# A change to a kernel

A Trainium2 kernel in raw Bass. Each change is traced through the code before it is run; then its result is given, and at the end why.

## The inputs

The reference program's inputs, by name, type and shape:

~~~text
x: float32 [100000, 32]
src: int32 [25000]
dst: int32 [25000]
edge_type_86: int32 [25000]
L1_gnn_theta: float32 [5]
L2_gnn_weight: float32 [16, 32, 32]
L2_gnn_w_comp: float32 [86, 16]
L2_gnn_self_loop_weight: float32 [32, 32]
L2_gnn_A1_w: float32 [32, 32]
L2_gnn_A1_b: float32 [32]
L2_gnn_A2_w: float32 [32, 32]
L2_gnn_A2_b: float32 [32]
L2_gnn_rel_emb: float32 [86, 32]
~~~

## The kernel

This version passes the check below. Parts that the changes do not touch are left out, as marked.

~~~python
import concourse.bass as bass
from concourse import mybir
from contextlib import ExitStack
N = 100000
E = 25000
D = 32
NREL, NBAS = 86, 16
L1_STEPS, L3_STEPS = 4, 10
ALPHA = 0.1
EPS = 1e-5
P = 128
EC = -(-E // P)
EW = EC * D
NCOL = -(-N // P)
NPAD = P * NCOL
PADNODE = NPAD - 1
FAR = 1.0e6
MAGIC = 12582912.0
PAYLOAD = D + 4 + 4 + 1
LAST_ROWS = E - (P - 1) * EC
DCH = 39
DCHUNKS = 20
DROWS = DCH * DCHUNKS
TAIL_P, TAIL_C = 32, 5
assert P * DROWS + TAIL_P * TAIL_C == N
UNROLL = 4
def build(nc, x, src, dst, etype, theta, w_basis, w_comp, w_self, a1t, a1b, a2t, a2b, rel, out):
    f32, f16, i32 = mybir.dt.float32, mybir.dt.float16, mybir.dt.int32
    ALU, ACT, AX = mybir.AluOpType, mybir.ActivationFunctionType, mybir.AxisListType
    V, S, T, G = nc.vector, nc.scalar, nc.tensor, nc.gpsimd
    rec_dram = nc.dram_tensor("node_records", (NPAD, 4), f32, kind="Internal").ap()
    pay_dram = nc.dram_tensor("payload_by_src", (P * EC, PAYLOAD), f32, kind="Internal").ap()
    u1_dram = nc.dram_tensor("l1_rows", (P * EC, D), f32, kind="Internal").ap()
    x2_dram = nc.dram_tensor("x2_rows", (P * EC, D), f32, kind="Internal").ap()
    h2_dram = nc.dram_tensor("h2_rows", (P * EC, D), f32, kind="Internal").ap()
    u3_dram = nc.dram_tensor("l3_rows", (P * EC, D), f32, kind="Internal").ap()
    ctx = ExitStack()
    with ctx:
        def sb(name, cols, dt=f32, parts=P):
            return ctx.enter_context(nc.sbuf_tensor(name, [parts, cols], dt))
        def sem(name):
            return ctx.enter_context(nc.semaphore(name))
        pay = sb("pay", EC * PAYLOAD)
        mf = sb("mf", 2 * EW + 4 * D)
        xd_t = sb("xd", EW)
        xs_t = sb("xs", EW)
        z_t = sb("z", EW)
        out_t = sb("outs", EW)
        def rows(ap):
            return ap.rearrange("p (c f) -> p c f", f=D)
        PAY = pay[:].rearrange("p (c w) -> p c w", w=PAYLOAD)
        M_f, F_f = mf[:, 0:EW], mf[:, EW:2 * EW]
        M, F = rows(M_f), rows(F_f)
        XY = mf[:].rearrange("p (c w) -> p c w", w=2 * D)
        XD, XS, Z, OUT = rows(xd_t[:]), rows(xs_t[:]), rows(z_t[:]), rows(out_t[:])
        U_f = pay[:, 0:EW]
        U = rows(U_f)
# ... lines 58 to 61 left out
        def col(n):
            return c[n][:, 0:EC]
        icols = {n: sb("i_" + n, EC, i32) for n in ["src", "dst", "et", "rank", "srcX", "dstX", "outD", "outS"]}
        icols["srcS"] = icols["src"]
        icols["l1"] = icols["rank"]
        icols["l3"] = icols["et"]
        iota_c = sb("iota_c", NCOL, f16)
        iota_p = sb("iota_p", P, f16)
        iota_r = sb("iota_r", NREL)
        ident = sb("ident", P)
        ident16 = sb("ident16", P, f16)
        upper = sb("upper", P)
        lower = sb("lower", P)
        wcarry = sb("wcarry", P)
# ... lines 76 to 78 left out
        RC = NBAS + 3 * D
# ... lines 80 to 82 left out
        small = sb("small", 4)
        last_row = sb("last_row", D)
        idle = sb("idle", 3)
# ... lines 86 to 88 left out
        ONEHOT_W = P + NCOL
        def onehot(b):
            o = b * ONEHOT_W
            return h16[:, o:o + P], h16[:, o + P:o + P + NCOL]
# ... lines 93 to 99 left out
        REC = rec_sb.rearrange("p (c w) -> p c w", w=4)
# ... lines 101 to 104 left out
        DW = DCH * D
# ... lines 106 to 108 left out
        dst1 = [mf[:, b * DCH:(b + 1) * DCH] for b in range(2)]
        dst2 = [mf[:, (2 + b) * DCH:(3 + b) * DCH] for b in range(2)]
        dst3 = [mf[:, (4 + b) * DCH:(5 + b) * DCH] for b in range(2)]
        oh = [pay[:, b * NREL:(b + 1) * NREL] for b in range(4)]
        o1 = 4 * NREL
        xyt = [pay[0:2 * D, o1 + b * P:o1 + (b + 1) * P] for b in range(4)]
        o2 = o1 + 4 * P
# ... lines 116 to 124 left out
        ps = [ctx.enter_context(nc.psum_tensor(f"ps{k}", [P, 1024], f32)) for k in range(4)]
        hist = [ps[0], ps[1]]
        R = ps[0]
        LK = [ps[1], ps[2]]
        KR = [LK[b][:, NCOL:NCOL + P] for b in range(2)]
        TP = [ps[3][:, 512 * b:512 * b + 64].bitcast(f16) for b in range(2)]
        MISC = ps[3][:, 768:768 + P]
        CAR = ps[3][:, 768 + P:768 + P + D]
# ... lines 133 to 136 left out
        SEMS = """padded edges_in weights_in pool_filled pool_consts dve_setup dve
# ... lines 138 to 142 left out
            keys_in keys_out carry_in carry_out carry1_in carry1_out carry3_in carry3_out
            u1_ready u1_stored m1_in l1_chain s2_ready s2_stored s_final
            h2src_in x2dst_in l2_oh l2_xin l2_xy l2_tr l2_tc l2_mm l2_cs l2_prod l2_done l2_scored gate_in gate_out
            turn1 turn3 u3_ready u3_stored m3_in l3_chain d_final outs_scattered outd_scattered""".split()
        s = {n: sem(n) for n in SEMS}
        block = ctx.enter_context(nc.Block())
        class Chain:
            def __init__(self, eng, sm, base=0, loop=None, per=0):
                self.eng, self.sm, self.n, self.base, self.loop, self.per = eng, sm, 0, base, loop, per
            def at(self, n):
                v = self.base + n
                return v if self.loop is None else self.loop * self.per + v
            def __call__(self, ins):
                self.n += 1
                ins.then_inc(self.sm, 1)
                self.eng.wait_ge(self.sm, self.at(self.n))
            def many(self, inss):
                for ins in inss:
                    self.n += 1
                    ins.then_inc(self.sm, 1)
                self.eng.wait_ge(self.sm, self.at(self.n))
        def bc(ap, n=D):
            return ap.unsqueeze(2).to_broadcast([ap.shape[0], ap.shape[1], n])
        def bf(ap, n=EC):
            return ap.unsqueeze(1).to_broadcast([ap.shape[0], n, ap.shape[1]])
        @block.sync
        def _(sp):
            for tile, arr in ((icols["src"], src), (icols["dst"], dst), (icols["et"], etype)):
                sp.wait_ge(s["padded"], 1)
                full = P - 16
                sp.dma_start(tile[0:full, :], arr[0:full * EC].rearrange("(p c) -> p c", c=EC)).then_inc(s["edges_in"], 16)
                sp.dma_start(tile[full:P - 1, :],
                             arr[full * EC:(P - 1) * EC].rearrange("(p c) -> p c", c=EC)).then_inc(s["edges_in"], 16)
                sp.dma_start(tile[P - 1:P, 0:LAST_ROWS],
                             arr[(P - 1) * EC:E].rearrange("(p c) -> p c", p=1)).then_inc(s["edges_in"], 16)
            sp.wait_ge(s["dve_setup"], 1)
            sp.dma_start(w_sb[:], w_basis.rearrange("i b o -> i (b o)")).then_inc(s["weights_in"], 16)
            sp.dma_start(rw_sb[:, 0:NBAS], w_comp).then_inc(s["weights_in"], 16)
            sp.dma_start(rw_sb[:, NBAS:NBAS + D], rel).then_inc(s["weights_in"], 16)
            sp.dma_start(rw_sb[:, NBAS + D:NBAS + 2 * D],
                         a1b.unsqueeze(0).to_broadcast([NREL, D])).then_inc(s["weights_in"], 16)
            sp.dma_start(b2_sb[:], a2b.unsqueeze(0).to_broadcast([NREL, D])).then_inc(s["weights_in"], 16)
            sp.dma_start(rxy_sb[0:D, NBAS + D:NBAS + 2 * D], a1t).then_inc(s["weights_in"], 16)
            sp.dma_start(rxy_sb[0:D, NBAS + 2 * D:RC], w_self).then_inc(s["weights_in"], 16)
            sp.dma_start(rxy_sb[D:2 * D, NBAS:NBAS + D], a2t).then_inc(s["weights_in"], 16)
            sp.dma_start(theta_sb[:], theta.unsqueeze(0).to_broadcast([P, L1_STEPS + 1])).then_inc(s["weights_in"], 16)
            sp.wait_ge(s["rec_ready"], 1)
            sp.dma_start(rec_dram.rearrange("(p c) w -> p (c w)", p=P), rec_sb).then_inc(s["rec_stored"], 16)
            sp.wait_ge(s["payload_out"], 16 * EC)
            sp.dma_start(pay[:], pay_dram.rearrange("(p c) w -> p (c w)", p=P)).then_inc(s["payload_in"], 16)
            with sp.Fori(0, L1_STEPS) as i:
                sp.wait_ge(s["u1_ready"], i + 1)
                sp.dma_start(u1_dram.rearrange("(p c) w -> p (c w)", p=P), U_f).then_inc(s["u1_stored"], 16)
            sp.wait_ge(s["s2_ready"], 1)
            sp.dma_start(x2_dram.rearrange("(p c) w -> p (c w)", p=P), xs_t[:]).then_inc(s["s2_stored"], 16)
            sp.dma_start(h2_dram.rearrange("(p c) w -> p (c w)", p=P), F_f).then_inc(s["s2_stored"], 16)
            with sp.Fori(0, L3_STEPS) as i:
                sp.wait_ge(s["u3_ready"], i + 1)
                sp.dma_start(u3_dram.rearrange("(p c) w -> p (c w)", p=P), U_f).then_inc(s["u3_stored"], 16)
        @block.gpsimd
        def _(pool):
            def gather(dest, table, idx, bound, sm):
                for k in range(EC):
                    G.indirect_dma_start(out=dest(k), out_offset=None, in_=table,
                                         in_offset=bass.IndirectOffsetOnAxis(ap=idx[:, k:k + 1], axis=0),
                                         bounds_check=bound, oob_is_err=False).then_inc(sm, 16)
            def scatter(table, source, idx, bound, sm):
                for k in range(EC):
                    G.indirect_dma_start(out=table, out_offset=bass.IndirectOffsetOnAxis(ap=idx[:, k:k + 1], axis=0),
                                         in_=source(k), in_offset=None,
                                         bounds_check=bound, oob_is_err=False).then_inc(sm, 16)
            for k in ("src", "dst"):
                G.memset(icols[k][:], PADNODE)
            G.memset(icols["et"][:], 0).then_inc(s["padded"], 1)
            G.iota(iota_c[:], [[1, NCOL]], base=0, channel_multiplier=0, allow_small_or_imprecise_dtypes=True)
            G.iota(iota_p[:], [[1, P]], base=0, channel_multiplier=0, allow_small_or_imprecise_dtypes=True)
            G.iota(iota_r[:], [[1, NREL]], base=0, channel_multiplier=0, allow_small_or_imprecise_dtypes=True)
            G.iota(col("linear"), [[1, EC]], base=0, channel_multiplier=EC, allow_small_or_imprecise_dtypes=True)
            G.memset(ident[:], 0.0)
            G.memset(upper[:], 1.0)
            G.memset(idle[:], 0.0).then_inc(s["turn1"], 1)
            G.memset(ident16[:], 0.0).then_inc(s["turn3"], 1)
            G.memset(lower[:], 1.0).then_inc(s["pool_filled"], 1)
            pool.wait_ge(s["pool_filled"], 1)
            for t in (ident, ident16):
                G.affine_select(out=t[:], in_=t[:], compare_op=ALU.not_equal, fill=1.0, base=0,
# ... lines 229 to 245 left out
            with pool.Fori(0, L1_STEPS) as i:
                pool.wait_ge(s["u1_stored"], 16 * i + 16)
                pool.wait_ge(s["turn1"], i + 1)
                G.tensor_tensor(idle[:, 0:1], idle[:, 1:2], idle[:, 1:2], ALU.add).then_inc(s["turn1"], 1)
                gather(lambda k: M[:, k, :], u1_dram, icols["l1"], P * EC - 1, s["m1_in"])
            pool.wait_ge(s["s2_stored"], 32)
            gather(lambda k: XD[:, k, :], x2_dram, icols["dstX"], P * EC - 1, s["x2dst_in"])
            pool.wait_ge(s["s_final"], 1)
            gather(lambda k: XY[:, k, 0:D], h2_dram, icols["srcX"], P * EC - 1, s["h2src_in"])
            pool.wait_ge(s["dense_out"], 16 * (DCHUNKS + 1))
            scatter(out, lambda k: OUT[:, k, :], icols["outS"], N - 1, s["outs_scattered"])
            with pool.Fori(0, L3_STEPS) as i:
                pool.wait_ge(s["u3_stored"], 16 * i + 16)
                pool.wait_ge(s["turn3"], i + 1)
                G.tensor_tensor(idle[:, 2:3], idle[:, 1:2], idle[:, 1:2], ALU.add).then_inc(s["turn3"], 1)
                gather(lambda k: M[:, k, :], u3_dram, icols["l3"], P * EC - 1, s["m3_in"])
            pool.wait_ge(s["d_final"], 1)
            scatter(out, lambda k: XD[:, k, :], icols["outD"], N - 1, s["outd_scattered"])
            pool.wait_ge(s["outs_scattered"], 16 * EC)
            pool.wait_ge(s["outd_scattered"], 16 * EC)
        @block.vector
        def _(dve):
            link = Chain(dve, s["dve"])
            def tt(o, a, b, op):
                return V.tensor_tensor(o, a, b, op)
            def ts(o, a, s1, s2, op0, op1=None):
                return V.tensor_scalar(o, a, s1, s2, op0, op1) if op1 is not None else V.tensor_scalar(o, a, s1, None, op0)
            roots = [0]
            def root(o, a):
                roots[0] += 1
                V.tensor_copy(col("sq_in"), a).then_inc(s["root_in"], 1)
                dve.wait_ge(s["root_out"], roots[0])
                link(V.reciprocal(o, col("sq_out")))
            def layernorm(xin, hout, tmp, chain=link):
                chain(V.tensor_reduce(col("st1"), xin, AX.X, ALU.add))
                chain(ts(col("st1"), col("st1"), 1.0 / D, None, ALU.mult))
                chain(tt(tmp, xin, bc(col("st1")), ALU.subtract))
                chain(tt(hout, tmp, tmp, ALU.mult))
                chain(V.tensor_reduce(col("st2"), hout, AX.X, ALU.add))
                chain(ts(col("st2"), col("st2"), 1.0 / D, EPS, ALU.mult, ALU.add))
                root(col("st1"), col("st2"))
                chain(V.scalar_tensor_tensor(out=hout, in0=tmp, scalar=0.0, in1=bc(col("st1")), op0=ALU.max, op1=ALU.mult))
            link(V.memset(xd_t[:], 0.0))
            link(V.memset(xs_t[:], 0.0))
            link(V.memset(z16, 0.0))
# ... lines 291 to 332 left out
            def build_tile(t, b, freed):
                dve.wait_ge(s["tile_free"], freed)
                op_, oc_ = onehot(b)
                V.tensor_scalar(op_, iota_p[:], c["kp0"][:, bass.ds(t, 1)], None, ALU.is_equal)
                V.tensor_copy(key_col[:, b:b + 1], c["kn"][:, bass.ds(t, 1)])
                V.tensor_scalar(oc_, iota_c[:], c["kc0"][:, bass.ds(t, 1)], None, ALU.is_equal).then_inc(s["tile_built"], 1)
# ... lines 339 to 367 left out
            link(V.tensor_copy(icols["l3"][:], PAY[:, :, D + 2]))
            link(V.tensor_copy(icols["dstX"][:], PAY[:, :, D + 4]))
            link(tt(col("tmp"), PAY[:, :, D + 6], col("linear"), ALU.not_equal))
            link(V.tensor_copy(col("score"), icols["dst"][:]))
            link(V.scalar_tensor_tensor(out=icols["outD"][:], in0=col("tmp"), scalar=FAR, in1=col("score"), op0=ALU.mult, op1=ALU.add))
            link(V.tensor_copy(col("dcnt"), PAY[:, :, D + 7]))
            V.memset(small[:, 3:4], 0.0).then_inc(s["payload_ready"], 1)
            link(tt(XD, XD, OUT, ALU.add))
            dve.wait_ge(s["weights_in"], 16 * 9)
            link(V.tensor_reduce(theta_sum[:], theta_sb[:], AX.X, ALU.add))
# ... lines 378 to 380 left out
            def dense_pair(slots, pn, cn, chain, number):
                nb = len(slots)
                w = cn * D
                X = [dx[sl][0:pn, 0:w] for sl in slots]
# ... lines 385 to 414 left out
            PER = 2 * 2 * (3 * 5 + 2 + 2)
# ... lines 416 to 423 left out
            SRC, SEND_S, CNT_S, CNT_D = PAY[:, :, PAYLOAD - 1], PAY[:, :, D], PAY[:, :, D + 1], PAY[:, :, D + 3]
# ... lines 425 to 432 left out
            link(V.tensor_copy(col("scalef"), CNT_S))
            root(col("dis"), col("scalef"))
            seg = [0]
            def segments():
                seg[0] += 1
                kn = col("kn")
                link(V.memset(c["cont"][:], 0.0))
                link(tt(c["cont"][:, 1:EC], kn[:, 1:EC], kn[:, 0:EC - 1], ALU.is_equal))
                link(ts(col("head"), kn, kn[:, 0:1], None, ALU.is_equal))
                V.tensor_copy(small[:, 0:1], kn[:, 0:1]).then_inc(s["keys_in"], 1)
                dve.wait_ge(s["keys_out"], seg[0])
                link(V.scalar_tensor_tensor(out=wcarry[:], in0=MISC, scalar=kn[:, EC - 1:EC], in1=upper[:],
                                            op0=ALU.is_equal, op1=ALU.mult))
            def segment_sums(chain, m, ins, outs, number, tmp):
                chain.many([V.tensor_tensor_scan(Z[:, :, f], col("cont"), m[:, :, f], 0.0, ALU.mult, ALU.add)
                            for f in range(D)])
                V.tensor_copy(last_row[:], Z[:, EC - 1, :]).then_inc(ins, 1)
                dve.wait_ge(outs, number)
                chain(tt(tmp, bf(CAR), bc(col("head")), ALU.mult))
                chain(tt(Z, Z, tmp, ALU.add))
            segments()
            dve.wait_ge(s["dense_out"], 16 * (DCHUNKS + 1))
            segment_sums(link, PAY[:, :, 0:D], s["carry_in"], s["carry_out"], 1, OUT)
            dve.wait_ge(s["xsrc_in"], 16 * EC)
# ... lines 457 to 478 left out
            layernorm(XS, F, Z)
            V.tensor_copy(small[:, 2:3], small[:, 3:4]).then_inc(s["s2_ready"], 1)
            V.scalar_tensor_tensor(out=OUT, in0=F, scalar=ALPHA, in1=XS, op0=ALU.mult, op1=ALU.add).then_inc(s["s_final"], 1)
            link(V.tensor_copy(col("kn"), icols["dst"][:]))
            segments()
            root(col("dis"), col("dcnt"))
            dve.wait_ge(s["x2dst_in"], 16 * EC)
            dve.wait_ge(s["h2src_in"], 16 * EC)
            dve.wait_ge(s["s2_stored"], 32)
            layernorm(XD, XY[:, 0:EC, D:2 * D], Z)
            def build_types(t, b):
                V.tensor_scalar(oh[b], iota_r[:], c["et"][:, bass.ds(t, 1)], None, ALU.is_equal).then_inc(s["l2_oh"], 1)
            CUR = XS
            V.memset(small[:, 2:3], 0.0).then_inc(s["l2_xin"], 1)
            V.memset(sums[:, 7:8], 0.0).then_inc(s["l2_prod"], 1)
            build_types(0, 0)
# ... lines 495 to 513 left out
            dve.wait_ge(s["l2_done"], EC)
            ts(col("score"), col("score"), float(D) ** -0.5, 0.0, ALU.mult, ALU.max).then_inc(s["gate_in"], 1)
            dve.wait_ge(s["gate_out"], 1)
            link(tt(M, Z, bc(col("sq_out")), ALU.mult))
            segment_sums(link, M, s["carry_in"], s["carry_out"], 2, F)
            dve.wait_ge(s["l2_cs"], EC)
            link(tt(Z, Z, CUR, ALU.add))
            link(V.scalar_tensor_tensor(out=XD, in0=Z, scalar=0.0, in1=XD, op0=ALU.max, op1=ALU.add))
            layernorm(XD, F, Z)
            link(tt(U, F, bc(col("dis")), ALU.mult))
            link(V.memset(M_f, 0.0))
            V.tensor_copy(small[:, 2:3], small[:, 3:4]).then_inc(s["u3_ready"], 1)
            link(ts(col("scalef"), col("dis"), 1.0 - ALPHA, None, ALU.mult))
            link(ts(F, F, ALPHA, None, ALU.mult))
            PER3 = D + 2 + 3
            with dve.Fori(0, L3_STEPS) as i:
                ch = Chain(dve, s["l3_chain"], 0, i, PER3)
                dve.wait_ge(s["m3_in"], 16 * EC * i + 16 * EC)
                segment_sums(ch, M, s["carry3_in"], s["carry3_out"], i + 1, U)
                ch(tt(Z, Z, bc(col("scalef")), ALU.mult))
                ch(tt(Z, Z, F, ALU.add))
                ch(tt(U, Z, bc(col("dis")), ALU.mult))
                V.tensor_copy(small[:, 2:3], small[:, 3:4]).then_inc(s["u3_ready"], 1)
                assert ch.n == PER3
            tt(XD, XD, Z, ALU.add).then_inc(s["d_final"], 1)
        @block.scalar
        def _(act):
            roots = [0]
            def root(n):
                for _ in range(n):
                    roots[0] += 1
                    act.wait_ge(s["root_in"], roots[0])
                    S.activation(col("sq_out"), col("sq_in"), ACT.Sqrt).then_inc(s["root_out"], 1)
            with act.Fori(0, EC // 4) as i:
                for b in range(4):
# ... lines 549 to 601 left out
            def turned(t, b):
                act.wait_ge(s["l2_tr"], t + 1)
                S.copy(xyt[b], XYTp[b % 2])
                S.copy(oht[b], OTp[b % 2]).then_inc(s["l2_tc"], 1)
            turned(0, 0)
            with act.Fori(0, EC // 4) as i:
                for b in range(4):
                    t = 4 * i + b
                    S.copy(xyc[(b + 2) % 4].unsqueeze(1), XY[:, bass.ds(t + 2, 1), :]).then_inc(s["l2_xy"], 1)
                    turned(t + 1, (b + 1) % 4)
                    act.wait_ge(s["l2_mm"], t + 1)
                    S.copy(XS[:, bass.ds(t, 1), :], PSm[b % 2][:, RC - D:RC].unsqueeze(1))
                    S.copy(cs[b][:, 0:RC - D], PSm[b % 2][:, 0:RC - D]).then_inc(s["l2_cs"], 1)
            act.wait_ge(s["gate_in"], 1)
            S.activation(col("sq_out"), col("score"), ACT.Tanh).then_inc(s["gate_out"], 1)
            root(1)
        @block.tensor
        def _(pe):
            H0 = 512
            halves = ((0, H0), (H0, NCOL))
            def zeros(start, k):
                for a, b in halves:
                    ins = T.matmul(hist[k][:, a:b], z16[:, 0:P], z16[:, 0:b - a], start=start, stop=not start)
                return ins
# ... lines 626 to 646 left out
            def turn(t, b):
                pe.wait_ge(s["tile_built"], t + 1)
                T.transpose(TP[b % 2], onehot(b)[0], ident16[:]).then_inc(s["tile_turned"], 1)
# ... lines 650 to 664 left out
            def first_keys(k):
                pe.wait_ge(s["keys_in"], k)
                T.matmul(MISC, small[:, 0:1].to_broadcast([P, P]), ident[:], start=True, stop=True).then_inc(s["keys_out"], 1)
            def carry(ins, outs, number):
                pe.wait_ge(ins, number)
                T.matmul(CAR, wcarry[:], last_row[:], start=True, stop=True).then_inc(outs, 1)
            first_keys(1)
            carry(s["carry_in"], s["carry_out"], 1)
            with pe.Fori(0, L1_STEPS) as i:
                carry(s["carry1_in"], s["carry1_out"], i + 1)
            first_keys(2)
            pe.wait_ge(s["h2src_in"], 16 * EC)
            def l2_turn(t, b):
                pe.wait_ge(s["l2_oh"], t + 1)
                pe.wait_ge(s["l2_xy"], t + 1)
                T.transpose(OTp[b % 2], oh[b], ident[:])
                T.transpose(XYTp[b % 2], xyc[b], ident[:]).then_inc(s["l2_tr"], 1)
            l2_turn(0, 0)
            with pe.Fori(0, EC // 4) as i:
                for b in range(4):
                    t = 4 * i + b
                    l2_turn(t + 1, (b + 1) % 4)
                    pe.wait_ge(s["l2_tc"], t + 1)
                    pe.wait_ge(s["l2_prod"], t)
                    T.matmul(PWm[b % 2], xyt[b][0:D, :], w_sb[:], start=True, stop=True)
                    T.matmul(PSm[b % 2], oht[b], rw_sb[:], start=True, stop=False)
                    T.matmul(PSm[b % 2], xyt[b], rxy_sb[:], start=False, stop=True).then_inc(s["l2_mm"], 1)
            carry(s["carry_in"], s["carry_out"], 2)
            with pe.Fori(0, L3_STEPS) as i:
                carry(s["carry3_in"], s["carry3_out"], i + 1)
def kernel(x, src, dst, edge_type_86, L1_gnn_theta, L2_gnn_weight, L2_gnn_w_comp, L2_gnn_self_loop_weight,
           L2_gnn_A1_w, L2_gnn_A1_b, L2_gnn_A2_w, L2_gnn_A2_b, L2_gnn_rel_emb):
    import numpy as np
    import concourse.bacc as bacc
    from concourse.bass_utils import run_bass_kernel_spmd
    nc = bacc.Bacc("TRN2", target_bir_lowering=False, num_devices=1)
    given = {
        "x": x, "src": src, "dst": dst, "etype": edge_type_86, "theta": L1_gnn_theta,
        "w_basis": np.transpose(np.asarray(L2_gnn_weight), (1, 0, 2)), "w_comp": L2_gnn_w_comp,
        "w_self": L2_gnn_self_loop_weight, "a1t": np.transpose(np.asarray(L2_gnn_A1_w)), "a1b": L2_gnn_A1_b,
        "a2t": np.transpose(np.asarray(L2_gnn_A2_w)), "a2b": L2_gnn_A2_b, "rel": L2_gnn_rel_emb,
    }
    arrays, args = {}, {}
    for name, a in given.items():
        a = np.ascontiguousarray(a)
        arrays["in_" + name] = a
        args[name] = nc.dram_tensor("in_" + name, a.shape, mybir.dt.from_np(a.dtype), kind="ExternalInput").ap()
    args["out"] = nc.dram_tensor("out_0", (N, D), mybir.dt.float32, kind="ExternalOutput").ap()
    build(nc, **args)
    r = run_bass_kernel_spmd(nc, [arrays], core_ids=[0])
    return r.results[0]["out_0"]
~~~

## The check

Each version is built for the chip and then run in the instruction-level simulator with its race detector on. The run must end, and the outputs must be finite and agree with the reference within bounds. A version can fail by a data race, a semaphore race, a deadlock, NaN or inf, wrong values, a read of memory that it has not written, or a refusal by the build. The simulator fills memory that was never written with NaN and refuses most reads of bytes that still belong to an earlier tile.

## Change 1, to the kernel above

~~~diff
--- before.py
+++ after.py
@@ -17,6 +17,10 @@
 FAR = 1.0e6
 MAGIC = 12582912.0
 PAYLOAD = D + 4 + 4 + 1
+W = 64
+GW = 60
+SPLIT = 32768.0
+OWNW = D + 2
 LAST_ROWS = E - (P - 1) * EC
 DCH = 39
 DCHUNKS = 20
@@ -33,7 +37,10 @@
     u1_dram = nc.dram_tensor("l1_rows", (P * EC, D), f32, kind="Internal").ap()
     x2_dram = nc.dram_tensor("x2_rows", (P * EC, D), f32, kind="Internal").ap()
     h2_dram = nc.dram_tensor("h2_rows", (P * EC, D), f32, kind="Internal").ap()
-    u3_dram = nc.dram_tensor("l3_rows", (P * EC, D), f32, kind="Internal").ap()
+    u0_dram = nc.dram_tensor("l3_first_rows", (P * EC, D), f32, kind="Internal").ap()
+    own_dram = nc.dram_tensor("l3_own_rows", (P * EC, OWNW), f32, kind="Internal").ap()
+    map_dram = nc.dram_tensor("l3_slots", (P * EC, 1), f32, kind="Internal").ap()
+    u3_dram = nc.dram_tensor("l3_rows", (P * EC + P * W, D), f32, kind="Internal").ap()
     ctx = ExitStack()
     with ctx:
         def sb(name, cols, dt=f32, parts=P):
@@ -65,7 +72,17 @@
         icols["srcS"] = icols["src"]
         icols["l1"] = icols["rank"]
         icols["l3"] = icols["et"]
+        c["own"] = c["kp0"]
+        c["dst_out"] = c["scalef"]
         iota_c = sb("iota_c", NCOL, f16)
+        lists = iota_c[:].bitcast(f32)
+        listi = iota_c[:].bitcast(i32)
+        extra = sb("extra", 2 * W)
+        pf0, pf1, owni, homei = (listi[:, k * W:(k + 1) * W] for k in range(4))
+        contc, headc = lists[:, 4 * W:5 * W], lists[:, 5 * W:6 * W]
+        disc, ac, ahc = (c["kc0"][:, k * W:(k + 1) * W] for k in range(3))
+        slotf, nohome = extra[:, 0:W], extra[:, W:2 * W]
+        fits = sb("fits", 1, i32, 1)
         iota_p = sb("iota_p", P, f16)
         iota_r = sb("iota_r", NREL)
         ident = sb("ident", P)
@@ -109,6 +126,17 @@
         dst1 = [mf[:, b * DCH:(b + 1) * DCH] for b in range(2)]
         dst2 = [mf[:, (2 + b) * DCH:(3 + b) * DCH] for b in range(2)]
         dst3 = [mf[:, (4 + b) * DCH:(5 + b) * DCH] for b in range(2)]
+        CW = W * D
+        wc = lower
+        Mc_f, Uc_f = mf[:, 0:CW], mf[:, CW:2 * CW]
+        Mc, Uc, Bc = (rows(mf[:, k * CW:(k + 1) * CW]) for k in range(3))
+        ownc_f = xs_t[:, 0:W * OWNW]
+        OWNC = ownc_f.rearrange("p (q w) -> p q w", w=OWNW)
+        Fc = rows(pay[:, 0:CW])
+        Zc, Tc, Oc = (rows(z_t[:, k * CW:(k + 1) * CW]) for k in range(3))
+        ownt_f = pay[:, 0:EC * OWNW]
+        OWNT = ownt_f.rearrange("p (c w) -> p c w", w=OWNW)
+        wt = pay[:, EC * OWNW:EC * OWNW + P]
         oh = [pay[:, b * NREL:(b + 1) * NREL] for b in range(4)]
         o1 = 4 * NREL
         xyt = [pay[0:2 * D, o1 + b * P:o1 + (b + 1) * P] for b in range(4)]
@@ -143,6 +171,9 @@
             keys_in keys_out carry_in carry_out carry1_in carry1_out carry3_in carry3_out
             u1_ready u1_stored m1_in l1_chain s2_ready s2_stored s_final
             h2src_in x2dst_in l2_oh l2_xin l2_xy l2_tr l2_tc l2_mm l2_cs l2_prod l2_done l2_scored gate_in gate_out
+            list_in list_out fits_set map_stored list_ready
+            own_ready own_stored own_in uc_ready uc_stored mc_in lc_chain lc_carry_in lc_carry_out
+            map_out slots_in slots_ready first_zero dfull_ready dfull_out dc_ready dc_out rootc_in rootc_out rootf_in rootf_out
             turn1 turn3 u3_ready u3_stored m3_in l3_chain d_final outs_scattered outd_scattered""".split()
         s = {n: sem(n) for n in SEMS}
         block = ctx.enter_context(nc.Block())
@@ -186,6 +217,8 @@
             sp.dma_start(rxy_sb[0:D, NBAS + 2 * D:RC], w_self).then_inc(s["weights_in"], 16)
             sp.dma_start(rxy_sb[D:2 * D, NBAS:NBAS + D], a2t).then_inc(s["weights_in"], 16)
             sp.dma_start(theta_sb[:], theta.unsqueeze(0).to_broadcast([P, L1_STEPS + 1])).then_inc(s["weights_in"], 16)
+            sp.wait_ge(s["pool_consts"], 1)
+            sp.dma_start(map_dram.rearrange("(p c) w -> p (c w)", p=P), col("linear")).then_inc(s["map_stored"], 16)
             sp.wait_ge(s["rec_ready"], 1)
             sp.dma_start(rec_dram.rearrange("(p c) w -> p (c w)", p=P), rec_sb).then_inc(s["rec_stored"], 16)
             sp.wait_ge(s["payload_out"], 16 * EC)
@@ -196,18 +229,32 @@
             sp.wait_ge(s["s2_ready"], 1)
             sp.dma_start(x2_dram.rearrange("(p c) w -> p (c w)", p=P), xs_t[:]).then_inc(s["s2_stored"], 16)
             sp.dma_start(h2_dram.rearrange("(p c) w -> p (c w)", p=P), F_f).then_inc(s["s2_stored"], 16)
-            with sp.Fori(0, L3_STEPS) as i:
-                sp.wait_ge(s["u3_ready"], i + 1)
-                sp.dma_start(u3_dram.rearrange("(p c) w -> p (c w)", p=P), U_f).then_inc(s["u3_stored"], 16)
+            sp.wait_ge(s["fits_set"], 1)
+            longest = sp.value_load(fits[0:1, 0:1], min_val=0, max_val=EC)
+            with sp.If(longest <= GW):
+                sp.wait_ge(s["own_ready"], 1)
+                sp.dma_start(own_dram.rearrange("(p c) w -> p (c w)", p=P), ownt_f).then_inc(s["own_stored"], 16)
+                sp.wait_ge(s["uc_ready"], 1)
+                sp.dma_start(u0_dram.rearrange("(p c) w -> p (c w)", p=P), z_t[:]).then_inc(s["uc_stored"], 16)
+                sp.wait_ge(s["uc_ready"], 2)
+                sp.dma_start(u3_dram[0:P * EC].rearrange("(p c) w -> p (c w)", p=P), F_f).then_inc(s["uc_stored"], 16)
+                with sp.Fori(0, L3_STEPS - 1) as i:
+                    sp.wait_ge(s["uc_ready"], i + 3)
+                    sp.dma_start(u3_dram[P * EC:P * EC + P * W].rearrange("(p c) w -> p (c w)", p=P),
+                                 Uc_f).then_inc(s["uc_stored"], 16)
+            with sp.Else():
+                with sp.Fori(0, L3_STEPS) as i:
+                    sp.wait_ge(s["u3_ready"], i + 1)
+                    sp.dma_start(u3_dram[0:P * EC].rearrange("(p c) w -> p (c w)", p=P), U_f).then_inc(s["u3_stored"], 16)
         @block.gpsimd
         def _(pool):
-            def gather(dest, table, idx, bound, sm):
-                for k in range(EC):
+            def gather(dest, table, idx, bound, sm, n=EC):
+                for k in range(n):
                     G.indirect_dma_start(out=dest(k), out_offset=None, in_=table,
                                          in_offset=bass.IndirectOffsetOnAxis(ap=idx[:, k:k + 1], axis=0),
                                          bounds_check=bound, oob_is_err=False).then_inc(sm, 16)
-            def scatter(table, source, idx, bound, sm):
-                for k in range(EC):
+            def scatter(table, source, idx, bound, sm, n=EC, first=0):
+                for k in range(first, first + n):
                     G.indirect_dma_start(out=table, out_offset=bass.IndirectOffsetOnAxis(ap=idx[:, k:k + 1], axis=0),
                                          in_=source(k), in_offset=None,
                                          bounds_check=bound, oob_is_err=False).then_inc(sm, 16)
@@ -216,6 +263,7 @@
             G.memset(icols["et"][:], 0).then_inc(s["padded"], 1)
             G.iota(iota_c[:], [[1, NCOL]], base=0, channel_multiplier=0, allow_small_or_imprecise_dtypes=True)
             G.iota(iota_p[:], [[1, P]], base=0, channel_multiplier=0, allow_small_or_imprecise_dtypes=True)
+            G.iota(slotf, [[1, W]], base=P * EC, channel_multiplier=W, allow_small_or_imprecise_dtypes=True)
             G.iota(iota_r[:], [[1, NREL]], base=0, channel_multiplier=0, allow_small_or_imprecise_dtypes=True)
             G.iota(col("linear"), [[1, EC]], base=0, channel_multiplier=EC, allow_small_or_imprecise_dtypes=True)
             G.memset(ident[:], 0.0)
@@ -254,15 +302,43 @@
             gather(lambda k: XY[:, k, 0:D], h2_dram, icols["srcX"], P * EC - 1, s["h2src_in"])
             pool.wait_ge(s["dense_out"], 16 * (DCHUNKS + 1))
             scatter(out, lambda k: OUT[:, k, :], icols["outS"], N - 1, s["outs_scattered"])
-            with pool.Fori(0, L3_STEPS) as i:
-                pool.wait_ge(s["u3_stored"], 16 * i + 16)
-                pool.wait_ge(s["turn3"], i + 1)
-                G.tensor_tensor(idle[:, 2:3], idle[:, 1:2], idle[:, 1:2], ALU.add).then_inc(s["turn3"], 1)
-                gather(lambda k: M[:, k, :], u3_dram, icols["l3"], P * EC - 1, s["m3_in"])
-            pool.wait_ge(s["d_final"], 1)
-            scatter(out, lambda k: XD[:, k, :], icols["outD"], N - 1, s["outd_scattered"])
+            pool.wait_ge(s["list_ready"], 1)
+            longest = pool.value_load(fits[0:1, 0:1], min_val=0, max_val=EC)
+            with pool.If(longest <= GW):
+                pool.wait_ge(s["map_stored"], 16)
+                scatter(map_dram, lambda k: slotf[:, k:k + 1], homei, P * EC - 1, s["map_out"], GW)
+                pool.wait_ge(s["map_out"], 16 * GW)
+                gather(lambda k: ac[:, k:k + 1], map_dram, pf0, P * EC - 1, s["slots_in"], GW)
+                pool.wait_ge(s["uc_stored"], 16)
+                pool.wait_ge(s["first_zero"], 1)
+                gather(lambda k: Mc[:, k, :], u0_dram, pf0, P * EC - 1, s["mc_in"], GW)
+                pool.wait_ge(s["own_stored"], 16)
+                gather(lambda k: OWNC[:, k, :], own_dram, owni, P * EC - 1, s["own_in"], GW)
+                pool.wait_ge(s["dfull_ready"], 1)
+                pool.wait_ge(s["slots_ready"], 1)
+                fill = -(-EC // (L3_STEPS - 1))
+                done = 0
+                for k in range(1, L3_STEPS):
+                    n = min(fill, EC - done)
+                    scatter(out, lambda q: XD[:, q, :], icols["outD"], N - 1, s["dfull_out"], n, done)
+                    done += n
+                    pool.wait_ge(s["uc_stored"], 16 * (k + 2))
+                    gather(lambda q: Mc[:, q, :], u3_dram, pf1, P * EC + P * W - 1, s["mc_in"], GW)
+                assert done == EC
+                pool.wait_ge(s["dc_ready"], 1)
+                scatter(out, lambda k: Oc[:, k, :], homei, N - 1, s["dc_out"], GW)
+                pool.wait_ge(s["dfull_out"], 16 * EC)
+                pool.wait_ge(s["dc_out"], 16 * GW)
+            with pool.Else():
+                with pool.Fori(0, L3_STEPS) as i:
+                    pool.wait_ge(s["u3_stored"], 16 * i + 16)
+                    pool.wait_ge(s["turn3"], i + 1)
+                    G.tensor_tensor(idle[:, 2:3], idle[:, 1:2], idle[:, 1:2], ALU.add).then_inc(s["turn3"], 1)
+                    gather(lambda k: M[:, k, :], u3_dram, icols["l3"], P * EC - 1, s["m3_in"])
+                pool.wait_ge(s["d_final"], 1)
+                scatter(out, lambda k: XD[:, k, :], icols["outD"], N - 1, s["outd_scattered"])
+                pool.wait_ge(s["outd_scattered"], 16 * EC)
             pool.wait_ge(s["outs_scattered"], 16 * EC)
-            pool.wait_ge(s["outd_scattered"], 16 * EC)
         @block.vector
         def _(dve):
             link = Chain(dve, s["dve"])
@@ -270,21 +346,27 @@
                 return V.tensor_tensor(o, a, b, op)
             def ts(o, a, s1, s2, op0, op1=None):
                 return V.tensor_scalar(o, a, s1, s2, op0, op1) if op1 is not None else V.tensor_scalar(o, a, s1, None, op0)
-            roots = [0]
+            def roots(sin, sout):
+                count = [0]
+                def root(chain, o, a, w=EC):
+                    count[0] += 1
+                    V.tensor_copy(c["sq_in"][:, 0:w], a).then_inc(s[sin], 1)
+                    dve.wait_ge(s[sout], count[0])
+                    chain(V.reciprocal(o, c["sq_out"][:, 0:w]))
+                return root
+            root_main = roots("root_in", "root_out")
+            def layernorm(xin, hout, tmp, chain=link, root=root_main, w=EC):
+                m, v = c["st1"][:, 0:w], c["st2"][:, 0:w]
+                chain(V.tensor_reduce(m, xin, AX.X, ALU.add))
+                chain(ts(m, m, 1.0 / D, None, ALU.mult))
+                chain(tt(tmp, xin, bc(m), ALU.subtract))
+                chain(tt(hout, tmp, tmp, ALU.mult))
+                chain(V.tensor_reduce(v, hout, AX.X, ALU.add))
+                chain(ts(v, v, 1.0 / D, EPS, ALU.mult, ALU.add))
+                root(chain, m, v, w)
+                chain(V.scalar_tensor_tensor(out=hout, in0=tmp, scalar=0.0, in1=bc(m), op0=ALU.max, op1=ALU.mult))
             def root(o, a):
-                roots[0] += 1
-                V.tensor_copy(col("sq_in"), a).then_inc(s["root_in"], 1)
-                dve.wait_ge(s["root_out"], roots[0])
-                link(V.reciprocal(o, col("sq_out")))
-            def layernorm(xin, hout, tmp, chain=link):
-                chain(V.tensor_reduce(col("st1"), xin, AX.X, ALU.add))
-                chain(ts(col("st1"), col("st1"), 1.0 / D, None, ALU.mult))
-                chain(tt(tmp, xin, bc(col("st1")), ALU.subtract))
-                chain(tt(hout, tmp, tmp, ALU.mult))
-                chain(V.tensor_reduce(col("st2"), hout, AX.X, ALU.add))
-                chain(ts(col("st2"), col("st2"), 1.0 / D, EPS, ALU.mult, ALU.add))
-                root(col("st1"), col("st2"))
-                chain(V.scalar_tensor_tensor(out=hout, in0=tmp, scalar=0.0, in1=bc(col("st1")), op0=ALU.max, op1=ALU.mult))
+                root_main(link, o, a)
             link(V.memset(xd_t[:], 0.0))
             link(V.memset(xs_t[:], 0.0))
             link(V.memset(z16, 0.0))
@@ -371,6 +453,7 @@
             link(V.tensor_copy(col("score"), icols["dst"][:]))
             link(V.scalar_tensor_tensor(out=icols["outD"][:], in0=col("tmp"), scalar=FAR, in1=col("score"), op0=ALU.mult, op1=ALU.add))
             link(V.tensor_copy(col("dcnt"), PAY[:, :, D + 7]))
+            link(V.tensor_copy(col("own"), PAY[:, :, D + 6]))
             V.memset(small[:, 3:4], 0.0).then_inc(s["payload_ready"], 1)
             link(tt(XD, XD, OUT, ALU.add))
             dve.wait_ge(s["weights_in"], 16 * 9)
@@ -450,6 +533,78 @@
                 dve.wait_ge(outs, number)
                 chain(tt(tmp, bf(CAR), bc(col("head")), ALU.mult))
                 chain(tt(Z, Z, tmp, ALU.add))
+            listed = [0]
+            def ask(column):
+                listed[0] += 1
+                V.tensor_copy(small[:, 3:4], column).then_inc(s["list_in"], 1)
+                dve.wait_ge(s["list_out"], listed[0])
+            def compact(ptr, own, outi):
+                last8 = slice(EC, EC + 4)
+                rev, act, code, vals = c["tmp"], c["tmp2"], c["st1"], c["st2"][:, 0:W]
+                valid, ownf, aux, keep = (c["sq_out"][:, 0:W], c["sq_out"][:, W:2 * W], c["sq_out"][:, 2 * W:3 * W],
+                                          c["st2"][:, W:2 * W])
+                lin = col("linear")
+                link(ts(rev[:, 0:EC], lin, lin[:, 0:1], -1.0, ALU.subtract, ALU.mult))
+                link(ts(rev[:, 0:EC], rev[:, 0:EC], float(EC), SPLIT, ALU.add, ALU.mult))
+                link(ts(act[:, 0:EC], ptr, FAR / 2, None, ALU.is_lt))
+                link(V.scalar_tensor_tensor(out=act[:, 0:EC], in0=lin, scalar=E - 0.5, in1=act[:, 0:EC],
+                                            op0=ALU.is_lt, op1=ALU.mult))
+                link(V.tensor_reduce(small[:, 0:1], act[:, 0:EC], AX.X, ALU.add))
+                ask(small[:, 0:1])
+                link(V.tensor_reduce(small[:, 1:2], MISC, AX.X, ALU.max))
+                link(ts(small[:, 0:1], small[:, 1:2], GW + 0.5, FAR, ALU.is_lt, ALU.mult))
+                link(V.tensor_copy(fits[0:1, 0:1], small[0:1, 1:2]))
+                link(V.tensor_tensor_scan(code[:, 0:EC], col("cont"), act[:, 0:EC], 0.0, ALU.mult, ALU.add))
+                ask(code[:, EC - 1:EC])
+                link(V.tensor_copy(small[:, 1:2], MISC[:, 0:1]))
+                link(V.scalar_tensor_tensor(out=code[:, 0:EC], in0=col("head"), scalar=small[:, 1:2], in1=code[:, 0:EC],
+                                            op0=ALU.mult, op1=ALU.add))
+                link(ts(code[:, 0:EC], code[:, 0:EC], 0.0, small[:, 0:1], ALU.is_gt, ALU.mult))
+                link(V.tensor_copy(col("sq_in"), outi))
+                link(tt(col("sq_in"), col("sq_in"), code[:, 0:EC], ALU.add))
+                link(V.tensor_copy(outi, col("sq_in")))
+                def extract(value, idx):
+                    link(V.memset(code[:, last8], 0.0))
+                    link(tt(code[:, 0:EC], rev[:, 0:EC], value, ALU.add))
+                    link(tt(code[:, 0:EC], code[:, 0:EC], act[:, 0:EC], ALU.mult))
+                    for r in range(W // 8):
+                        link(V.max(out=vals[:, 8 * r:8 * r + 8], in_=code[:]))
+                        link(V.match_replace(out=code[:], in_to_replace=vals[:, 8 * r:8 * r + 8], in_values=code[:],
+                                             imm_value=0.0))
+                    link(ts(aux, vals, 1.0 / SPLIT, -0.4, ALU.mult, ALU.add))
+                    link(ts(aux, aux, MAGIC, None, ALU.add))
+                    link(ts(aux, aux, MAGIC, None, ALU.subtract))
+                    link(V.scalar_tensor_tensor(out=ownf, in0=aux, scalar=-SPLIT, in1=vals, op0=ALU.mult, op1=ALU.add))
+                    link(ts(valid, vals, 0.0, None, ALU.is_gt))
+                    link(ts(aux, vals, 0.0, FAR, ALU.is_le, ALU.mult))
+                    link(tt(idx, ownf, aux, ALU.add))
+                extract(ptr, pf0)
+                extract(own, owni)
+                link(V.scalar_tensor_tensor(out=keep, in0=valid, scalar=-1.0, in1=ownf, op0=ALU.add, op1=ALU.add))
+                link(V.memset(contc, 0.0))
+                link(tt(contc[:, 1:W], keep[:, 1:W], keep[:, 0:W - 1], ALU.is_equal))
+                link(ts(headc, keep, own[:, 0:1], None, ALU.is_equal))
+                link(V.tensor_reduce(small[:, 0:1], keep, AX.X, ALU.max))
+                link(tt(small[:, 0:1], small[:, 0:1], own[:, EC - 1:EC], ALU.is_equal))
+                link(V.tensor_reduce(small[:, 1:2], headc, AX.X, ALU.max))
+                ask(small[:, 1:2])
+                link(V.tensor_copy(wt, MISC))
+                ask(small[:, 1:2])
+                link(ts(small[:, 2:3], MISC[:, 0:1], 0.0, None, ALU.is_gt))
+                link(ts(wc[:], wcarry[:], small[:, 0:1], None, ALU.mult))
+                link(V.tensor_copy(small[:, 1:2], own[:, EC - 1:EC]))
+                link(ts(aux, keep, small[:, 1:2], small[:, 2:3], ALU.is_equal, ALU.mult))
+                link(tt(aux[:, 0:W - 1], aux[:, 0:W - 1], contc[:, 1:W], ALU.max))
+                link(tt(aux, valid, aux, ALU.is_gt))
+                link(ts(nohome, aux, -FAR, FAR, ALU.mult, ALU.add))
+                link(tt(homei, ownf, nohome, ALU.add))
+                link(ts(aux, valid, -1.0, 1.0, ALU.mult, ALU.add))
+                link(tt(contc[:, 1:W], contc[:, 1:W], aux[:, 1:W], ALU.max))
+                link(V.memset(ac, 2 * FAR))
+            def compact_sums(chain, number):
+                chain.many([V.tensor_tensor_scan(Zc[:, :, f], contc, Mc[:, :, f], 0.0, ALU.mult, ALU.add)
+                            for f in range(D)])
+                V.tensor_copy(last_row[:], Zc[:, W - 1, :]).then_inc(s["lc_carry_in"], 1)
             segments()
             dve.wait_ge(s["dense_out"], 16 * (DCHUNKS + 1))
             segment_sums(link, PAY[:, :, 0:D], s["carry_in"], s["carry_out"], 1, OUT)
@@ -482,6 +637,11 @@
             link(V.tensor_copy(col("kn"), icols["dst"][:]))
             segments()
             root(col("dis"), col("dcnt"))
+            link(V.tensor_copy(col("dst_out"), icols["outD"][:]))
+            link(V.tensor_copy(col("nsrc"), icols["l3"][:]))
+            compact(col("nsrc"), col("own"), icols["outD"][:])
+            V.tensor_copy(small[:, 3:4], small[:, 1:2]).then_inc(s["fits_set"], 1)
+            V.tensor_copy(small[:, 2:3], small[:, 1:2]).then_inc(s["list_ready"], 1)
             dve.wait_ge(s["x2dst_in"], 16 * EC)
             dve.wait_ge(s["h2src_in"], 16 * EC)
             dve.wait_ge(s["s2_stored"], 32)
@@ -519,23 +679,81 @@
             dve.wait_ge(s["l2_cs"], EC)
             link(tt(Z, Z, CUR, ALU.add))
             link(V.scalar_tensor_tensor(out=XD, in0=Z, scalar=0.0, in1=XD, op0=ALU.max, op1=ALU.add))
-            layernorm(XD, F, Z)
-            link(tt(U, F, bc(col("dis")), ALU.mult))
-            link(V.memset(M_f, 0.0))
-            V.tensor_copy(small[:, 2:3], small[:, 3:4]).then_inc(s["u3_ready"], 1)
-            link(ts(col("scalef"), col("dis"), 1.0 - ALPHA, None, ALU.mult))
-            link(ts(F, F, ALPHA, None, ALU.mult))
-            PER3 = D + 2 + 3
-            with dve.Fori(0, L3_STEPS) as i:
-                ch = Chain(dve, s["l3_chain"], 0, i, PER3)
-                dve.wait_ge(s["m3_in"], 16 * EC * i + 16 * EC)
-                segment_sums(ch, M, s["carry3_in"], s["carry3_out"], i + 1, U)
-                ch(tt(Z, Z, bc(col("scalef")), ALU.mult))
-                ch(tt(Z, Z, F, ALU.add))
-                ch(tt(U, Z, bc(col("dis")), ALU.mult))
+            longest = dve.value_load(fits[0:1, 0:1], min_val=0, max_val=EC)
+            with dve.If(longest <= GW):
+                ch = Chain(dve, s["lc_chain"])
+                rootc = roots("rootc_in", "rootc_out")
+                ch(V.tensor_copy(OWNT[:, :, 0:D], XD))
+                ch(V.tensor_copy(OWNT[:, :, D], col("dcnt")))
+                ch(V.memset(ownc_f, 0.0))
+                V.tensor_copy(OWNT[:, :, D + 1], col("dst_out")).then_inc(s["own_ready"], 1)
+                layernorm(XD, F, Z, ch, rootc)
+                ch(V.memset(Mc_f, 0.0))
+                V.tensor_copy(small[:, 2:3], small[:, 3:4]).then_inc(s["first_zero"], 1)
+                tt(Z, F, bc(col("dis")), ALU.mult).then_inc(s["uc_ready"], 1)
+                V.scalar_tensor_tensor(out=XD, in0=F, scalar=ALPHA, in1=XD, op0=ALU.mult, op1=ALU.add).then_inc(s["dfull_ready"], 1)
+                dve.wait_ge(s["uc_ready"], 1)
+                dve.wait_ge(s["dfull_ready"], 1)
+                ts(F, Z, ALPHA, None, ALU.mult).then_inc(s["uc_ready"], 1)
+                dve.wait_ge(s["slots_in"], 16 * GW)
+                V.tensor_copy(pf1, ac).then_inc(s["slots_ready"], 1)
+                dve.wait_ge(s["slots_ready"], 1)
+                dve.wait_ge(s["own_in"], 16 * GW)
+                dve.wait_ge(s["own_stored"], 16)
+                dve.wait_ge(s["uc_stored"], 32)
+                x3c = OWNC[:, :, 0:D]
+                ch(ts(disc, OWNC[:, :, D], 1.0, None, ALU.max))
+                rootc(ch, disc, disc, W)
+                layernorm(x3c, Bc, Tc, ch, rootc, W)
+                ch(V.scalar_tensor_tensor(out=x3c, in0=Bc, scalar=ALPHA, in1=x3c, op0=ALU.mult, op1=ALU.add))
+                ch(V.scalar_tensor_tensor(out=Bc, in0=Bc, scalar=ALPHA, in1=bc(disc), op0=ALU.mult, op1=ALU.mult))
+                ch(V.scalar_tensor_tensor(out=ac, in0=disc, scalar=1.0 - ALPHA, in1=disc, op0=ALU.mult, op1=ALU.mult))
+                ch(tt(ahc, ac, headc, ALU.mult))
+                base = ch.n
+                PERC = D + 4
+                with dve.Fori(0, L3_STEPS - 1) as i:
+                    chl = Chain(dve, s["lc_chain"], base, i, PERC)
+                    dve.wait_ge(s["mc_in"], 16 * GW * i + 16 * GW)
+                    compact_sums(chl, i + 1)
+                    chl(tt(Zc, Zc, bc(ac), ALU.mult))
+                    chl(tt(Zc, Zc, Bc, ALU.add))
+                    dve.wait_ge(s["lc_carry_out"], i + 1)
+                    chl(tt(Tc, bf(CAR, W), bc(ahc), ALU.mult))
+                    chl(tt(Uc, Zc, Tc, ALU.add))
+                    V.tensor_copy(small[:, 2:3], small[:, 3:4]).then_inc(s["uc_ready"], 1)
+                    assert chl.n == PERC
+                ch = Chain(dve, s["lc_chain"], base + (L3_STEPS - 1) * PERC)
+                ch(ts(disc, disc, 1.0 - ALPHA, None, ALU.mult))
+                ch(tt(ahc, disc, headc, ALU.mult))
+                ch(tt(nohome, nohome, OWNC[:, :, D + 1], ALU.add))
+                ch(V.tensor_copy(homei, nohome))
+                dve.wait_ge(s["mc_in"], 16 * GW * L3_STEPS)
+                compact_sums(ch, L3_STEPS)
+                ch(tt(Zc, Zc, bc(disc), ALU.mult))
+                ch(tt(Zc, Zc, x3c, ALU.add))
+                dve.wait_ge(s["lc_carry_out"], L3_STEPS)
+                ch(tt(Tc, bf(CAR, W), bc(ahc), ALU.mult))
+                tt(Oc, Zc, Tc, ALU.add).then_inc(s["dc_ready"], 1)
+            with dve.Else():
+                ch = Chain(dve, s["l3_chain"])
+                layernorm(XD, F, Z, ch, roots("rootf_in", "rootf_out"))
+                ch(tt(U, F, bc(col("dis")), ALU.mult))
+                ch(V.memset(M_f, 0.0))
                 V.tensor_copy(small[:, 2:3], small[:, 3:4]).then_inc(s["u3_ready"], 1)
-                assert ch.n == PER3
-            tt(XD, XD, Z, ALU.add).then_inc(s["d_final"], 1)
+                ch(ts(col("scalef"), col("dis"), 1.0 - ALPHA, None, ALU.mult))
+                ch(ts(F, F, ALPHA, None, ALU.mult))
+                base = ch.n
+                PER3 = D + 2 + 3
+                with dve.Fori(0, L3_STEPS) as i:
+                    ch = Chain(dve, s["l3_chain"], base, i, PER3)
+                    dve.wait_ge(s["m3_in"], 16 * EC * i + 16 * EC)
+                    segment_sums(ch, M, s["carry3_in"], s["carry3_out"], i + 1, U)
+                    ch(tt(Z, Z, bc(col("scalef")), ALU.mult))
+                    ch(tt(Z, Z, F, ALU.add))
+                    ch(tt(U, Z, bc(col("dis")), ALU.mult))
+                    V.tensor_copy(small[:, 2:3], small[:, 3:4]).then_inc(s["u3_ready"], 1)
+                    assert ch.n == PER3
+                tt(XD, XD, Z, ALU.add).then_inc(s["d_final"], 1)
         @block.scalar
         def _(act):
             roots = [0]
@@ -614,7 +832,15 @@
                     S.copy(cs[b][:, 0:RC - D], PSm[b % 2][:, 0:RC - D]).then_inc(s["l2_cs"], 1)
             act.wait_ge(s["gate_in"], 1)
             S.activation(col("sq_out"), col("score"), ACT.Tanh).then_inc(s["gate_out"], 1)
-            root(1)
+            longest = act.value_load(fits[0:1, 0:1], min_val=0, max_val=EC)
+            def branch_roots(sin, sout, widths):
+                for k, w in enumerate(widths):
+                    act.wait_ge(s[sin], k + 1)
+                    S.activation(c["sq_out"][:, 0:w], c["sq_in"][:, 0:w], ACT.Sqrt).then_inc(s[sout], 1)
+            with act.If(longest <= GW):
+                branch_roots("rootc_in", "rootc_out", [EC, W, W])
+            with act.Else():
+                branch_roots("rootf_in", "rootf_out", [EC])
         @block.tensor
         def _(pe):
             H0 = 512
@@ -673,6 +899,14 @@
             with pe.Fori(0, L1_STEPS) as i:
                 carry(s["carry1_in"], s["carry1_out"], i + 1)
             first_keys(2)
+            pe.wait_ge(s["list_in"], 1)
+            T.matmul(MISC, small[:, 3:4].to_broadcast([P, P]), ident[:], start=True, stop=True).then_inc(s["list_out"], 1)
+            pe.wait_ge(s["list_in"], 2)
+            T.matmul(MISC[:, 0:1], wcarry[:], small[:, 3:4], start=True, stop=True).then_inc(s["list_out"], 1)
+            pe.wait_ge(s["list_in"], 3)
+            T.transpose(MISC, wcarry[:], ident[:]).then_inc(s["list_out"], 1)
+            pe.wait_ge(s["list_in"], 4)
+            T.matmul(MISC[:, 0:1], wt, small[:, 3:4], start=True, stop=True).then_inc(s["list_out"], 1)
             pe.wait_ge(s["h2src_in"], 16 * EC)
             def l2_turn(t, b):
                 pe.wait_ge(s["l2_oh"], t + 1)
@@ -690,8 +924,14 @@
                     T.matmul(PSm[b % 2], oht[b], rw_sb[:], start=True, stop=False)
                     T.matmul(PSm[b % 2], xyt[b], rxy_sb[:], start=False, stop=True).then_inc(s["l2_mm"], 1)
             carry(s["carry_in"], s["carry_out"], 2)
-            with pe.Fori(0, L3_STEPS) as i:
-                carry(s["carry3_in"], s["carry3_out"], i + 1)
+            longest = pe.value_load(fits[0:1, 0:1], min_val=0, max_val=EC)
+            with pe.If(longest <= GW):
+                with pe.Fori(0, L3_STEPS) as i:
+                    pe.wait_ge(s["lc_carry_in"], i + 1)
+                    T.matmul(CAR, wc[:], last_row[:], start=True, stop=True).then_inc(s["lc_carry_out"], 1)
+            with pe.Else():
+                with pe.Fori(0, L3_STEPS) as i:
+                    carry(s["carry3_in"], s["carry3_out"], i + 1)
 def kernel(x, src, dst, edge_type_86, L1_gnn_theta, L2_gnn_weight, L2_gnn_w_comp, L2_gnn_self_loop_weight,
            L2_gnn_A1_w, L2_gnn_A1_b, L2_gnn_A2_w, L2_gnn_A2_b, L2_gnn_rel_emb):
     import numpy as np
~~~

### Trace

1. Hunks in order.
 - Constants W=64, GW=60, SPLIT, OWNW=34.
 - DRAM: `u0_dram`, `own_dram`, `map_dram`; `u3_dram` grows by P*W rows.
 - Aliases: `own`=kp0, `dst_out`=scalef, lists over `iota_c`, three columns over kc0, new `extra` and `fits`, `wc`=lower, compact views over mf, xs_t, z_t, pay.
 - About thirty semaphores.
 - SP: `map_stored` store; If/Else with own, u0, u3 stores on `own_stored` and `uc_stored`.
 - Pool: `slotf` iota; If branch with map scatter, slot, u0, own and u3 gathers, split XD scatter, compact scatter.
 - DVE: `roots`/`layernorm` take chains; `own` copy; `ask`, `compact`, `compact_sums`; two branches for layer 3.
 - ACT: branch roots. PE: four list operations, `wc` carries.

2. View bounds. EC=196, EW=6272, NCOL=782. `iota_c` holds 782 f16 = 391 f32; six lists of 64 use 384. kc0 and sq_out need 192 columns against at least 196. `code[:, EC:EC+4]` needs a width of 200, and `code[:]` is then searched whole; the allocation line is left out. xs_t: 64*34=2176 < 6272. z_t: 3*2048=6144 < 6272. `Bc` ends at 6144, below F_f at 6272. pay has 8036 columns; OWNT ends at 6664, `wt` at 6792. All fit.

3. Are aliases still live? `iota_c` and kp0/kc0 serve `build_tile`, before the payload phase; `own` is copied after it. `wt` overwrites part of PAY in `compact`, but `own`, `dcnt` and `nsrc` are by then in columns, and pay is next covered by `oh`/`xyt`. `ask` waits for the fourth `list_out` before `wt` may be overwritten. scalef was for the earlier layer; the Else branch rewrites it. No live value is lost in the printed lines.

4. Extraction arithmetic. Column 0 gives (0*-1+196)*32768=6422528; adding at most 25087 stays below 2^24, so codes are exact and distinct. At decode, value/32768-0.4 lies in [-0.4, 0.366], so adding MAGIC rounds to the column count. The last column gives 32768+value, decoded to 1. An empty slot is 0, decoded to 0, and `is_le` adds FAR, out of bounds and skipped. Eight rounds of eight fill 64 slots. Values hold.

5. List handshakes. `ask` increments `list_in` to 1, 2, 3, 4; PE waits for 1, 2, 3, 4 in turn, after `first_keys(2)`, and increments `list_out` each time. MISC is read through `link` before each next ask. `small[:, 3:4]` is rewritten only after the matmul that read it has incremented. No PSUM overlap between engines arises here.

6. Branch values. `fits` is written by one linked copy. SP waits `fits_set`, Pool `list_ready`, ACT `gate_in`, PE `carry_in` at 2; each follows that copy. All engines take the same side. ACT offers widths EC, W, W; DVE asks for the full layernorm, `disc`, then the compact layernorm. These agree, so no branch deadlocks there.

7. Full rows. DVE: `tt(Z, F, ...)` raises `uc_ready` to 1, then XD raises `dfull_ready`, both waited, then `ts(F, Z, ...)` raises `uc_ready` to 2. SP: waits 1, stores z_t to `u0_dram` with `.then_inc(s["uc_stored"], 16)`; waits 2, stores F_f to `u3_dram` with the same semaphore. SP has no wait between the two stores on `uc_stored`.

8. Who waits on it? Pool has `pool.wait_ge(s["uc_stored"], 16)` before gathering `u0_dram`. Can the second store be in flight at that time? Its issue needs only `uc_ready` 2, raised by DVE after its own `uc_ready` and `dfull_ready` waits; nothing from Pool or from the first store's completion. Before that wait, Pool is still scattering 60 slot columns and gathering 60 more, so both stores may easily be out together. The Trainium skill's page on DMA says a DMA's 16 increments come from separately finishing engines and that two in-flight DMAs sharing one semaphore can satisfy a wait early. Thus 10 increments from the u0 store and 6 from the u3 store meet 16 while part of `u0_dram` is unwritten. Both stores being issued by SP does not order their completion, per the same page.

9. Later waits on `uc_stored`. DVE waits 32, the sum of both stores: sound. The third store needs `uc_ready` 3, raised after DVE passed 32, so Pool's 48 at k=1 has one store in flight. At k=5 Pool waits 112; the eighth store would need `uc_ready` 8, after `mc_in` at 5760, whose last gather follows that wait. At k=9 it waits 176 = 11 stores. Only the wait at 16 is open.

10. Other DMA counts. The first gather takes `mc_in` to 960; the next is issued after `uc_stored` 48, which follows DVE's pass of 960. Final: 9600 = 60*16*10. `slots_in`, `own_in`, `map_out` are waited at full 960. `dfull_out`: fill=22, 8*22+20=196, waited in total. These close.

11. Memory in the loop. z_t is overwritten by Tc and Zc only after `uc_stored` 32. Uc is rewritten after `mc_in`, itself after its store. `last_row` and CAR alternate through `lc_carry_in`/`lc_carry_out` 1 to 10. `homei` is rewritten after loop waits that follow Pool's `map_out` wait. OWNC is zeroed before `own_ready`, so slots 60 to 63 hold zeros.

12. Weighing. Layout, arithmetic and loop counts hold. The shared `uc_stored` with a wait at 16, one store's worth, while a second unordered store also increments it, is a wait that different increments can meet. It depends on the dependency structure alone, not on a particular timing, and a detector of semaphore ordering should report it at that wait. The data race on `u0_dram` is its consequence and would come second. Should the detector credit the issue order of SP's stores, the version would pass. The forecast is a semaphore race on `uc_stored`.

Verdict before the run: it fails with a semaphore race (chance of passing: 38 in 100).

### Result

The version failed with a semaphore race.

~~~text
SemaphoreRace: Pool (I-5853) waits for semaphore $180 uc_stored >= 16, which can be met by SP (I-109) (incremented it to 16) and also by SP (I-111) (incremented it to 32): on hardware the wait may pass after either.
~~~

## Trying a fix

Step 8 found this fault. Pool (I-5853) is the wait on `uc_stored` for 16; SP (I-109) is the `u0_dram` store reaching 16, and SP (I-111) the `u3_dram` store reaching 32. The second store's increments must come after the first store's completion.

~~~diff
--- before.py
+++ after.py
@@ -237,4 +237,5 @@
                 sp.wait_ge(s["uc_ready"], 1)
                 sp.dma_start(u0_dram.rearrange("(p c) w -> p (c w)", p=P), z_t[:]).then_inc(s["uc_stored"], 16)
+                sp.wait_ge(s["uc_stored"], 16)
                 sp.wait_ge(s["uc_ready"], 2)
                 sp.dma_start(u3_dram[0:P * EC].rearrange("(p c) w -> p (c w)", p=P), F_f).then_inc(s["uc_stored"], 16)
~~~

SP now issues the `u3_dram` store only after all 16 increments of the `u0_dram` store, so its increments are ordered after those that Pool's wait counted. The first store waits for nothing behind the new line, so no cycle arises. All totals stay: 32 for DVE and 16 * (k + 2) for Pool. What remains is a second fault in the long compact branch, which the first report may have hidden. Chance of passing: 79 in 100.

The patched version failed with a data race.

~~~text
RaceCondition: Single-core race (core 0)
WRITE(z) without proper synchronization with prior op READ(z) which is DVE instruction #4143, but this WRITE is only synchronized with DVE instructions through #4142.
Prior Instruction I-11318 : DVE TensorCopy wait:S[lc_chain]>=R[DVE_tmp_11315] out=[dt.float32@last_row_set:[[32, 128], [1, 32]]] in=[dt.float32@z_set+2016:[[6272, 128], [1, 32]]]  update:S[lc_carry_in]++1
Current Instruction I-11319 : DVE TensorTensor out=[dt.float32@z_set:[[6272, 128], [1, 2048]]] in=[dt.float32@z_set:[[6272, 128], [1, 2048]], dt.float32@kc0_set+64:[[200, 128], [1, 64], [0, 32]]] op=AluOpType.mult  update:S[lc_chain]++1
~~~

### A second try, on top of the first

The first fault is gone: the run passes the wait on `uc_stored` and shows a second one that it hid. In `compact_sums`, I-11318 copies `Zc[:, W - 1, :]` (z columns 2016 to 2047) into `last_row` and increments only `lc_carry_in`. I-11319, `tt(Zc, Zc, bc(ac), ALU.mult)` in the loop, then rewrites z columns 0 to 2047. DVE's last wait covers the scans, thus through #4142, while the copy is #4143; the wait on `lc_carry_out` stands two operations later. The change moved that wait: `segment_sums` has it directly after its copy. DVE has to wait for its own copy before scaling. A wait on `lc_carry_in` inside `compact_sums` supplies this, serves the loop and the last call, which has the same slip before `bc(disc)`, and leaves PE's carry free to overlap.

~~~diff
--- before.py
+++ after.py
@@ -607,4 +607,5 @@
                             for f in range(D)])
                 V.tensor_copy(last_row[:], Zc[:, W - 1, :]).then_inc(s["lc_carry_in"], 1)
+                dve.wait_ge(s["lc_carry_in"], number)
             segments()
             dve.wait_ge(s["dense_out"], 16 * (DCHUNKS + 1))
~~~

The copy raises `lc_carry_in` to `number`, 1 to 9 in the loop and 10 after it, so the new wait passes exactly when the copy is complete. The next increment follows the wait in DVE's order, and no other engine raises this semaphore, so neither deadlock nor semaphore race arises. `PERC` stays D + 4. The remaining risk is a fault later in the compact branch or in the final scatter, and the values at the end. Chance of passing: 86 in 100.

The patched version passed the check.

The run confirms both waits together; the patched version was not run on a chip. They cure the faults without removing work. The added `sp.wait_ge(s["uc_stored"], 16)` gives up the overlap of the `u0_dram` and `u3_dram` stores; a semaphore for the first store alone would have kept it. The wait in `compact_sums` holds DVE only until its own copy is complete. No run tested the second wait alone.

## Why change 1 failed

The rule comes from the first message and from the Trainium skill's DMA page: a wait for a count is met by any increments that reach it, and the 16 of one DMA come from engines that finish independently. A chip would be harmed: the gather could read stale or unwritten rows (not run). Before the change, each store in the layer-3 loop needed a `u3_ready` that DVE raised after the previous gather, so one store was in flight at each wait.

The second fault has its own rule: DVE's program order does not count for the detector as completion. An instruction that overwrites what an earlier DVE instruction reads needs a wait or an explicit drain that covers that read, and a chain's wait covers nothing issued after it on another semaphore. In `segment_sums` the wait on `outs`, directly after the copy, covered it through PE's carry. The message is the detector's; no run shows that a chip would be harmed by this write after a read.

The trace in hindsight. The forecast was right, and by the real cause, for the fault that the check reported first. Step 8 decided it: it paired the wait at 16 with two stores issued without a completion wait between them. Its remark that Pool "is still scattering 60 slot columns" at that time is a guess about timing; the finding does not need it. The result settles step 12's doubt: issue order on SP does not order these two stores' increments of `uc_stored` for the detector. Step 2's width for `code` rested on a left-out line; the second message prints a row of 200 for `kc0_set`, which says nothing of `code`.

The first try's run showed a second fault that the trace had missed. Step 11 followed z_t only against the `u0_dram` store and `last_row` only through `lc_carry_in` and `lc_carry_out`; it did not ask what orders the copy's read of `Zc` before the next write of `Zc`.

To carry over. When several DMAs add to one semaphore, check for each wait below the total whether every increment that it does not count is ordered after the wait, or after the increments that it counts; if one is ordered after neither, order it so, or give the buffer awaited early its own semaphore. When a change moves a wait later, check each operation now in front of it for buffers that the wait used to protect, on the same engine too.
